# A change to a kernel

A Trainium2 kernel in raw Bass for eight cores. Each change is traced through the code before it is run; then its result is given, and at the end why.

## The inputs

From the reference program:

~~~python
kernel_name = 'mk_early_fusion_d1_tok_img2048_r4_c209aa'
~~~

The reference program's inputs, by name, type and shape, before any split over the cores:

~~~text
x: float32 [8, 192, 64, 2]
txt: float32 [8, 128, 512]
L0_tok_log_dt: float32 [192]
L0_tok_B_ri: float32 [192, 64, 2]
L0_tok_inv_A_real: float32 [192, 64]
L0_tok_A_imag: float32 [192, 64]
L0_attn_Wq: float32 [512, 512]
L0_attn_Wk: float32 [512, 128]
L0_attn_Wv: float32 [512, 128]
L0_attn_Wo: float32 [512, 512]
L0_ffn_w1: float32 [2048, 512]
L0_ffn_b1: float32 [2048]
L0_ffn_w2: float32 [512, 2048]
L0_ffn_b2: float32 [512]
~~~

## The kernel

This version passes the check below. Parts that the changes do not touch are left out, as marked.

~~~python
from contextlib import ExitStack
import numpy as np
import concourse.bass as bass
from concourse import mybir
from concourse.alu_op_type import AluOpType as ALU
ACT = mybir.ActivationFunctionType
AX = mybir.AxisListType
F32 = mybir.dt.float32
BF16 = mybir.dt.bfloat16
I32 = mybir.dt.int32
CORES = 8
P = 128
TOK, TXT, D = 192, 128, 512
SEQ = TOK + TXT
# ... lines 15 to 17 left out
HEADS, KV, DK = 32, 8, 16
GQ = HEADS // KV
PAIRS = DK // 2
INNER = 2048
KC = D // P
# ... lines 23 to 40 left out
def spread(ap, axis, n):
    ap = ap.unsqueeze(axis)
    shape = list(ap.shape)
    shape[axis] = n
    return ap.to_broadcast(shape)
class Chain:
    def __init__(self, engine, sem):
        self.engine, self.sem, self.k = engine, sem, 0
    def link(self, ins):
        self.k += 1
        ins.then_inc(self.sem, 1)
    def wait(self, step=None):
        self.engine.wait_ge(self.sem, self.k if step is None else step)
# ... lines 54 to 76 left out
def lay_out(x, txt, L0_tok_log_dt, L0_tok_B_ri, L0_tok_inv_A_real, L0_tok_A_imag, L0_attn_Wq, L0_attn_Wk, L0_attn_Wv, L0_attn_Wo,
# ... lines 78 to 86 left out
    by_groups = lambda w: arr(w).reshape(KC, 2, GQ, DK, D).transpose(0, 2, 1, 3, 4).reshape(D, D)
# ... lines 88 to 90 left out
    same = {
        "rope": rope, "consts": consts, "padding": padding, "wq": split(L0_attn_Wq), "wk": split(L0_attn_Wk),
        "wv": blocks(L0_attn_Wv, KC), "wo": blocks(by_groups(L0_attn_Wo), KC),
        "w1": blocks(arr(L0_ffn_w1).T, KC), "w2": blocks(arr(L0_ffn_w2).T, IC),
        "b1": np.ascontiguousarray(arr(L0_ffn_b1)), "b2": np.ascontiguousarray(arr(L0_ffn_b2)),
    }
    maps = []
    for core in range(CORES):
        own = {"ssm": np.ascontiguousarray(np.stack(shared + parts(arr(x)[core]), axis=1)), "txt": np.ascontiguousarray(arr(txt)[core])}
        maps.append({**same, **own})
    return maps
MAGNITUDE = 0x7FFFFFFF
def state_space(nc, env, ssm_in, X, heads):
    with ExitStack() as ctx:
        sb = lambda n, s, d=F32: ctx.enter_context(nc.sbuf_tensor(n, s, d))
        sem = lambda n: ctx.enter_context(nc.semaphore(n))
# ... lines 107 to 113 left out
        S = {n: small[:, j, :] for j, n in enumerate(single)} | {n: wide[:, j] for j, n in enumerate(pairs)}
# ... lines 115 to 128 left out
        UNITS = ((0, 10), (10, 20), (20, 30), (30, 32))
# ... lines 130 to 132 left out
        s_raw, s_coefs, s_quarter, s_dve = sem("s_ssm_rates_in"), sem("s_ssm_coefs_in"), sem("s_quarter"), sem("s_ssm_dve")
        s_ex, s_rate, s_arate, s_exp, s_turns, s_blocks = (sem(n) for n in ("s_decay", "s_rate", "s_log_decay", "s_small_exp", "s_turns", "s_block_turns"))
        s_magv, s_magw, s_xv, s_rv, s_wv, s_av, s_sv = (sem(n) for n in ("s_mag_v", "s_mag_w", "s_steps_v", "s_rounded_v", "s_wrapped_v", "s_abs_v", "s_sines_v"))
        s_xw, s_rw, s_ww, s_aw, s_sw = (sem(n) for n in ("s_steps_w", "s_rounded_w", "s_wrapped_w", "s_abs_w", "s_sines_w"))
        s_coefph, s_coefsin, s_v, s_w = sem("s_coef_phase"), sem("s_coef_sines"), sem("s_v_ready"), sem("s_w_ready")
        s_kmm, s_kact, s_kdve, s_kturn, s_kx = (sem(n) for n in ("s_k_ready", "s_k_copied_act", "s_k_copied_dve", "s_k_turned", "s_k_rows"))
# ... lines 139 to 164 left out
        def _(act):
# ... lines 166 to 176 left out
            go(S["E1"], S["AR"], ACT.Exp).then_inc(s_exp, 1)
            go(S["TH"], S["AR"], ACT.Tanh, scale=0.5).then_inc(s_exp, 1)
# ... lines 179 to 216 left out
        def _(dve):
# ... lines 218 to 228 left out
            two = lambda x: spread(g(x), 1, 2)
# ... lines 230 to 334 left out
            dve.wait_ge(s_exp, 2)
# ... lines 336 to 361 left out
            by = lambda j: spread(S["Q"][:, j], 1, 2 * NW)
# ... lines 363 to 420 left out
class Heads:
    ROWS = 3 * DK
    def __init__(self, nc, sb, sem, k_rows, q_rows, padding):
        self.nc, self.padding = nc, padding
        self.q = sb("heads_q", [P, HEADS, SEQ], BF16)
        self.k = sb("heads_k", [P, KV, SEQ], BF16)
        self.s_fill = sem("s_heads_filled")
        self.s_in = [sem(f"s_heads_in{u}") for u in range(3)]
        self.s_stored = [sem(f"s_parts_stored{u}") for u in range(3)]
        self.rows = (KV * PAIRS, P, P)
        self.scratch = [k_rows, q_rows[0:HEADS // 2], q_rows[HEADS // 2:HEADS]]
    def fill(self, engine):
        zeros, ones = self.padding[0:1, :], self.padding[1:2, 0:KV * SEQ // 2]
        fills = ((self.k[32:64, :, :], ones), (self.k[64:P, :, :], zeros[:, 0:KV * SEQ // 2]), (self.q[32:P, :, :], zeros))
# ... lines 435 to 437 left out
    def more(self, sb):
        self.v = sb("heads_v", [P, 2, KV, 2 * DK])
        self.v_last = sb("heads_v_last", [P, KV, 2 * DK])
# ... lines 441 to 449 left out
        both, high = (dst[DK:3 * DK], dst[0:DK]) if u == 0 else (dst[0:2 * DK], dst[2 * DK:3 * DK])
        engine.dma_start(both, rows).then_inc(self.s_in[u], 16)
        engine.dma_start(high, rows[0:DK]).then_inc(self.s_in[u], 16)
def project(nc, env, heads, X, signs):
    with ExitStack() as ctx:
        sb = lambda n, s, d=F32: ctx.enter_context(nc.sbuf_tensor(n, s, d))
        sem = lambda n: ctx.enter_context(nc.semaphore(n))
# ... lines 457 to 465 left out
        psV = ctx.enter_context(nc.psum_tensor("psV", [P, NT, KV, DK], F32))
        s_ln, s_var, s_rstd, s_z, s_zt, s_zout = (sem(n) for n in ("s_ln1", "s_ln1_var", "s_ln1_rstd", "s_z", "s_z_turned", "s_z_out"))
        s_power, s_qk, s_v = (sem(n) for n in ("s_ln1_power", "s_qk", "s_v"))
        s_prod, s_rot, s_hi, s_lo = (sem(n) for n in ("s_rope_products", "s_rope_sums", "s_rope_hi", "s_rope_lo"))
        UNITS = ((KV * PAIRS, "wk", 0), (P, "wq", 0), (P, "wq", P))
# ... lines 471 to 533 left out
        @block.scalar
        def _(act):
            act.wait_ge(env["s_consts"], 16)
            nc.scalar.copy(env["identb"][:, :], ident)
            nc.scalar.copy(env["maskb"][:, :], consts[:, P:MASKS])
            for k in (0, 2):
                act.wait_ge(s_zt, k + 1)
                nc.scalar.copy(zT[:, k, :], psT[k]).then_inc(s_zout, 1)
            for u, (rows, _, _) in enumerate(UNITS):
                for i in range(signs.DURING_PROJECTION[u]):
                    chunk = sum(signs.DURING_PROJECTION[:u]) + i
                    signs.sign(act, chunk)
                    signs.size(act, chunk)
                for eo in range(2):
                    act.wait_ge(s_rot, 2 * u + eo + 1)
                    nc.scalar.copy(parts[0:rows, u, 0, eo], rot[0:rows, u % 2, eo]).then_inc(s_hi, 1)
            nc.scalar.activation(warm[:, :], ident[:, 0:1], ACT.Exp)
            act.wait_ge(s_v, 1)
            for odd in range(2):
                values = slice(DK * odd, DK * odd + DK)
                nc.scalar.copy(heads.v[:, :, odd::2, values], psV[:, 0:2, odd::2])
                nc.scalar.copy(heads.v_last[:, odd::2, values], psV[:, 2, odd::2])
        @block.tensor
        def _(pe):
            pe.wait_ge(env["s_attn_w"], 64)
            for _ in range(CLOCK):
                nc.tensor.matmul(psV[:, 0].rearrange("p g d -> p (g d)"), ident, consts[:, 0:KV * DK], start=True, stop=True)
            for t, (t0, r) in enumerate(TILES):
                pe.wait_ge(s_z, t + 1)
                for k in range(KC):
                    mm = nc.tensor.transpose(psT[k][:, t0:t0 + r], Z[0:r, t, k * P:(k + 1) * P], ident[0:r, 0:r])
                    if t == NT - 1:
                        mm.then_inc(s_zt, 1)
            pe.wait_ge(s_zout, KC)
            for u, (rows, name, c0) in enumerate(UNITS):
                if u == 2:
                    pe.wait_ge(s_prod, 4)
                if u == 0:
                    for k in range(KC):
                        for eo in range(2):
                            mm = nc.tensor.matmul(psE[0][eo * rows:(eo + 1) * rows, 0, 0:SEQ], env[name][:, k, eo, :], zT[:, k, :],
                                                  start=(k == 0), stop=(k == KC - 1))
                else:
                    for eo in range(2):
                        for k in range(KC):
                            mm = nc.tensor.matmul(psE[u % 2][:, eo, 0:SEQ], env[name][:, k, eo, c0:c0 + P], zT[:, k, :],
                                                  start=(k == 0), stop=(k == KC - 1))
                mm.then_inc(s_qk, 1)
            for t, (t0, r, p0) in enumerate(((0, P, 0), (P, P, 0), (2 * P, 64, 0), (2 * P, 64, 64))):
                for k in range(KC):
                    mm = nc.tensor.matmul(psV[p0:p0 + r, min(t, 2)].rearrange("p g d -> p (g d)"), zT[:, k, t0:t0 + r], env["wv"][:, k, :],
                                          start=(k == 0), stop=(k == KC - 1))
            mm.then_inc(s_v, 1)
def project_heads(nc, env, k, done=None, tiles=range(NT)):
    for t in tiles:
        t0, r = TILES[t]
        for p0 in range(0, P, r):
            mm = nc.tensor.matmul(env["banks"][t][p0:p0 + r, :], env["att"][:, k, t0:t0 + r], env["wo"][:, k, :], start=(k == 0), stop=(k == KC - 1))
        if done is not None:
            mm.then_inc(done, 1)
def attention(nc, env, heads, X, signs):
    with ExitStack() as ctx:
        sb = lambda n, s, d=F32: ctx.enter_context(nc.sbuf_tensor(n, s, d))
        sem = lambda n: ctx.enter_context(nc.semaphore(n))
        consts, maskb, identb = env["consts"], env["maskb"], env["identb"]
        hide, hide2, hideT, hideT2 = maskb[:, 0:P], maskb[:, P:P + 64], maskb[:, P + 64:2 * P + 64], maskb[:, 2 * P + 64:3 * P]
        q, kk = heads.q, heads.k
        lower, upper = consts[:, HALVES:HALVES + 1], consts[:, HALVES + 1:HALVES + 2]
        R, RM = heads.ROWS, heads.ROWS + 2
        mx, mx2 = sb("mx", [P, 2, HEADS]), sb("mx2", [P, HEADS // 2])
        mh, mh2 = sb("mh", [P, KV, 2, 2, GQ], BF16), sb("mh2", [P, KV, 2, 2], BF16)
        mT, mT2 = sb("mT", [2 * GQ, KV, 2 * P], BF16), sb("mT2", [GQ, KV, P], BF16)
        prob = sb("prob", [P, 2, 2 * GQ, 512])
        warm = sb("gelu_table", [P, 1])
        prob2 = sb("prob2", [P, KC, 4, 64])
        num, den, rden = sb("num", [P, SEQ]), sb("den", [P, SEQ]), sb("rden", [P, SEQ])
        odd_num, odd_den = sb("odd_num", [P, SEQ]), sb("odd_den", [P, SEQ])
        att = env["att"]
        RING, psM = NT, env["banks"]
        psS = [ctx.enter_context(nc.psum_tensor(f"psS{i}", [P, 512], F32)) for i in range(RING)]
# ... lines 614 to 619 stand in the diff
        UNITS, LATER = 5, SEQ - P
        uses, tiles, AHEAD = [], [], 3
        for g in range(-AHEAD, KV):
            m = g + AHEAD
            for unit in range(UNITS):
                if m < KV:
                    uses.append(("max", m, unit))
                if unit == 1 and 0 <= m - 1 < KV:
                    uses.append(("turn", m - 1))
            if g >= 0:
                tiles += [("head", GQ * g + h) for h in range(GQ)]
                if g % 2:
                    tiles.append(("last", g // 2))
        EVEN_WEIGHTED, ODD_WEIGHTED, ODD_PART, JOIN, IN_PLACE, INVERT, NORMALISE, PROJECT = 4, 0, 1, (1, 0), (1, 1), ((1, 2), (1, 3)), (1, 4), (0, 1, 2)
        TAIL = ["weighted", (1, 0), "in place", (1, 1), (2, 0), (3, 0)]
        SPANS = (slice(0, P), slice(P, SEQ))
        number = {what: n for n, what in enumerate(uses)}
        place = {what: n for n, what in enumerate(tiles)}
        @block.sync
        def _(sp):
            heads.load(sp, 2)
            for g in range(KV):
                sp.wait_ge(s_free, number[("turn", g)] + 1)
                rows = q[R:RM, GQ * g:GQ * g + GQ]
                sp.dma_start(rows[:, :, 0:2 * P], mT[:, g, :]).then_inc(s_mrow[g], 16)
                sp.dma_start(rows[:, :, 2 * P:SEQ].rearrange("r (u e) t -> r u e t", e=2), mT2[:, g, :].rearrange("p (e t) -> p e t", e=2)).then_inc(s_mrow[g], 16)
            b1_in, b2_in = env["bias_in"]
            sp.dma_start(env["b1"][:, :], b1_in.partition_broadcast(P)).then_inc(env["s_bias"], 16)
            sp.dma_start(env["b2"][:, :], b2_in.partition_broadcast(P)).then_inc(env["s_bias"], 16)
            for half in range(2):
                rows, c = slice(half * P // 2, (half + 1) * P // 2), half * INNER // 2
                sp.dma_start(env["b1_halves"][rows, :], b1_in[c:c + INNER // 2].partition_broadcast(P // 2)).then_inc(env["s_bias"], 16)
            for g in range(KV):
                sp.wait_ge(s_mrow[g], 32)
        @block.tensor
        def _(pe):
            def bank(*what):
                n = number[what]
                if n >= RING:
                    pe.wait_ge(s_free, n - RING + 1)
                return psM[n % RING]
            def score_bank(*what):
                n = place[what]
                if n >= RING:
                    pe.wait_ge(s_exp, n - RING + 1)
                return psS[n % RING]
            def maxima(g, unit):
                o = bank("max", g, unit)
                qr, k = q, kk
                head = GQ * g + 2 * ((unit - 1) % 2)
                if unit == 0:
                    for h in range(GQ):
                        nc.tensor.matmul(o[:, h * P:(h + 1) * P], qr[:, GQ * g + h, 0:P], k[:, g, 0:P], start=(h == 0), stop=False, skip_group_check=True)
                    mm = nc.tensor.matmul(o[:, :].rearrange("p (h k) -> p h k", h=GQ), identb[:, :], spread(hide, 1, GQ), start=False, stop=True, skip_group_check=True)
                elif unit < 3:
                    for h in range(2):
                        nc.tensor.matmul(o[:, h * 2 * P:(h + 1) * 2 * P], qr[:, head + h, P:2 * P], k[:, g, 0:2 * P], start=(h == 0), stop=False, skip_group_check=True)
                    mm = nc.tensor.matmul(o[:, :].rearrange("p (h k) -> p h k", h=2)[:, :, P:2 * P], identb[:, :], spread(hide, 1, 2), start=False, stop=True, skip_group_check=True)
                else:
                    nc.tensor.matmul(o[:, 2 * P:SEQ], identb[:, :], hide2, start=True, stop=False, skip_group_check=True)
                    for h in range(2):
                        mm = nc.tensor.matmul(o[64 * h:64 * h + 64, 0:SEQ], qr[:, head + h, 2 * P:SEQ], k[:, g, :], start=False, stop=(h == 1), skip_group_check=True)
                mm.then_inc(s_use, 1)
            def turn(g):
                pe.wait_ge(s_mh, 2 * g + 2)
                o = bank("turn", g)[:, :].bitcast(BF16)
                nc.tensor.transpose(o[0:GQ, 2 * P:3 * P], mh2[:, g].rearrange("p r u -> p (r u)"), identb[:, :])
                for t in range(2):
                    mm = nc.tensor.transpose(o[0:2 * GQ, t * P:(t + 1) * P], mh[:, g, t].rearrange("p r h -> p (r h)"), identb[:, :])
                mm.then_inc(s_use, 1)
            def scores(head):
                g = head // GQ
                if head % GQ == 0:
# ... lines 693 to 701 stand in the diff
                for j in range(4):
                    for h in range(2):
                        head = 2 * GQ * m + 2 * j + h
                        mm = nc.tensor.matmul(o[64 * h:64 * h + 64, j, :], kk[:, head // GQ, 2 * P:SEQ], q[:, head, 2 * P:SEQ],
                                              start=False, stop=(j == 3), skip_group_check=True)
# ... lines 707 to 713 stand in the diff
                for part in range(2):
                    c, cols = (slice(0, SEQ), slice(LATER, 512)) if part == 0 else (slice(P, SEQ), slice(0, LATER))
                    for h in range(GQ):
                        nc.tensor.matmul(o[32 * h:32 * h + 32, c], heads.v[:, part, g, :], prob[:, m % 2, GQ * odd + h, cols],
                                         start=(part == 0), stop=False, skip_group_check=True)
            def weighted_last(g):
                m, odd = g // 2, g % 2
                pe.wait_ge(s_exp, place[("last", m)] + 1)
                o = psW[odd]
                for h in range(GQ):
                    half = slice(64 * (h % 2), 64 * (h % 2) + 64)
                    mm = nc.tensor.matmul(o[32 * h:32 * h + 32, 2 * P:SEQ], heads.v_last[half, g, :], prob2[half, m, 2 * odd + h // 2, :],
                                          start=False, stop=True, skip_group_check=True)
                mm.then_inc(s_nd, 1)
            def sums_in_place(m):
                pe.wait_ge(s_den, m + 1)
                pe.wait_ge(s_odd, 2 * m + 2)
                nc.tensor.matmul(psW[1][:, 0:SEQ], heads.swap[:, :], den[:, :], start=True, stop=True).then_inc(s_swap, 1)
            for g in range(-AHEAD, KV):
                m = g + AHEAD
                if m == KV // 2:
                    pe.wait_ge(heads.s_in[2], 32)
                for unit in range(UNITS):
                    if m < KV:
                        maxima(m, unit)
                    if g >= 0 and unit < GQ:
                        scores(GQ * g + unit)
                    if unit == 1 and 0 <= m - 1 < KV:
                        turn(m - 1)
                    if unit == EVEN_WEIGHTED and g >= 0 and g % 2:
                        weighted(g - 1)
                    if unit == ODD_WEIGHTED and g >= 2 and g % 2 == 0:
                        weighted_last(g - 2)
                        weighted(g - 1)
                        weighted_last(g - 1)
                    if (g % 2, unit) == IN_PLACE and g >= 2:
                        sums_in_place(g // 2 - 1)
                    if unit in PROJECT and g == KV - 1:
                        pe.wait_ge(s_free, len(uses))
                        pe.wait_ge(s_att, 2)
                        project_heads(nc, env, 0, tiles=(PROJECT.index(unit),))
                if g >= 0 and g % 2:
                    last_scores(g // 2)
            for step in TAIL:
                if step == "weighted":
                    weighted(KV - 1)
                    for g in (KV - 2, KV - 1):
                        weighted_last(g)
                elif step == "in place":
                    sums_in_place(KC - 1)
                else:
                    k, t = step
                    pe.wait_ge(s_att, 2 * k + 1 if t == 0 else 2 * k + 2)
                    project_heads(nc, env, k, env["s_wo"] if k == KC - 1 else None, tiles=(t,))
        @block.scalar
        def _(act):
            first, EARLY = sum(signs.DURING_PROJECTION), 4
            LOAD_EVERY, MADE_AFTER = 4, (9, 11, 13, 15, 17, 18, 22, 30, 32, 35)
            assert first + EARLY + len(MADE_AFTER) // 2 == signs.BEFORE_LAYERS
            for i in range(signs.RING, first + EARLY):
                signs.load(act, i)
            for i in range(first, first + EARLY):
                signs.sign(act, i)
                signs.size(act, i)
            def odd_part(m):
                act.wait_ge(s_nd, 2 * m + 2)
                for n, (to, mask, read) in enumerate(((odd_den, lower, s_den), (odd_num, upper, s_num))):
                    if m:
                        act.wait_ge(read, m)
                    nc.scalar.activation(to[:, :], psW[1][:, 0:SEQ], ACT.Copy, scale=mask).then_inc(s_odd, 1)
            for n, (what, i) in enumerate(tiles):
                act.wait_ge(s_kk, n + 1)
                o = psS[n % RING]
                if what == "head":
                    g = i // GQ
                    if g >= 4 and i % (2 * GQ) == 0:
                        act.wait_ge(s_nd, g - 2)
                    nc.scalar.activation(prob[:, (g // 2) % 2, i % (2 * GQ), :], o[:, :], ACT.Exp, scale=DK ** -0.5).then_inc(s_exp, 1)
                else:
                    nc.scalar.activation(prob2[:, i].rearrange("p j t -> p (j t)"), o[:, 0:256], ACT.Exp, scale=DK ** -0.5).then_inc(s_exp, 1)
                if what == "head" and i // GQ >= 2 and i % (2 * GQ) == ODD_PART:
                    odd_part(i // (2 * GQ) - 1)
                chunk = first + EARLY + n // LOAD_EVERY
                if n % LOAD_EVERY == 0 and chunk < signs.CHUNKS:
                    signs.load(act, chunk)
                for j, after in enumerate(MADE_AFTER):
                    if after == n:
                        made = first + EARLY + j // 2
                        signs.size(act, made) if j % 2 else signs.sign(act, made)
            odd_part(KC - 1)
            act.wait_ge(s_exp, len(tiles))
            nc.scalar.activation(warm[:, :], consts[:, 0:1], ACT.Gelu)
        @block.vector
        def _(dve):
            ch = Chain(dve, s_split)
            def maxima(g, unit):
                n = number[("max", g, unit)]
                dve.wait_ge(s_use, n + 1)
                o, h = psM[n % RING], GQ * g + 2 * ((unit - 1) % 2)
                if unit == 0:
                    to, of = mx[:, 0, GQ * g:GQ * g + GQ], o[:, :].rearrange("p (h k) -> p h k", h=GQ)
                elif unit < 3:
                    to, of = mx[:, 1, h:h + 2], o[:, :].rearrange("p (h k) -> p h k", h=2)
                else:
                    to, of = mx2[:, h // 2:h // 2 + 1], o[:, 0:SEQ]
                done(nc.vector.tensor_reduce(to, of, AX.X, ALU.max, negate=True), n)
            def done(ins, n):
                ins.then_inc(s_free, 1)
            def turned(g):
                n = number[("turn", g)]
                dve.wait_ge(s_use, n + 1)
                o = psM[n % RING][:, :].bitcast(BF16)
                ch.link(nc.vector.tensor_copy(mT2[:, g, :], o[0:GQ, 2 * P:3 * P]))
                ch.wait()
                nc.vector.tensor_copy(mT[:, g, :], o[0:2 * GQ, 0:2 * P]).then_inc(s_free, 1)
            def join(m):
                stt = nc.vector.scalar_tensor_tensor
                even = psW[0][:, 0:SEQ]
                dve.wait_ge(s_nd, 2 * m + 1)
                dve.wait_ge(s_odd, 2 * m + 1)
                if m:
                    dve.wait_ge(s_swap, m)
                stt(out=den[:, :], in0=even, scalar=upper, in1=odd_den[:, :], op0=ALU.mult, op1=ALU.add).then_inc(s_den, 1)
                dve.wait_ge(s_odd, 2 * m + 2)
                if m:
                    dve.wait_ge(s_att, 2 * m)
                stt(out=num[:, :], in0=even, scalar=lower, in1=odd_num[:, :], op0=ALU.mult, op1=ALU.add).then_inc(s_num, 1)
            def invert(m, span):
                dve.wait_ge(s_swap, m + 1)
                c = SPANS[span]
                nc.vector.reciprocal(rden[:, c], psW[1][:, c]).then_inc(s_rden, 1)
            def normalise(m, span):
                dve.wait_ge(s_rden, 2 * m + span + 1)
                dve.wait_ge(s_num, m + 1)
                c = SPANS[span]
                nc.vector.tensor_tensor(att[:, m, c], num[:, c], rden[:, c], ALU.mult).then_inc(s_att, 1)
            for g in range(-AHEAD, KV):
                m = g + AHEAD
                for unit in range(UNITS):
                    if m < KV:
                        maxima(m, unit)
                    if unit == 1 and 0 <= m - 1 < KV:
                        turned(m - 1)
                    if g >= 2:
                        now = (g % 2, unit)
                        if now == JOIN:
                            join(g // 2 - 1)
                        if now in INVERT:
                            invert(g // 2 - 1, INVERT.index(now))
                        if now == NORMALISE:
                            for span in range(2):
                                normalise(g // 2 - 1, span)
            join(KC - 1)
            for span in range(2):
                invert(KC - 1, span)
# ... lines 869 to 875 stand in the diff
                nc.gpsimd.tensor_copy(mh2[:, g, 0, :], mx2[:, u]).then_inc(s_part, 1)
# ... lines 877 to 882 stand in the diff
    CHUNKS = 2 * D * INNER // (P * CHUNK)
    DURING_PROJECTION, BEFORE_LAYERS = (2, 1, 2), 14
    def __init__(self, nc, sb, sem, w1, w2):
        self.nc = nc
        self.w1, self.w2 = sb("w1_signs", [P, KC, INNER], BF16), sb("w2_signs", [P, IC, D], BF16)
        half = self.CHUNKS // 2
        self.stage, self.sizes = sb("w_stage", [P, self.RING, self.CHUNK]), sb("w_sizes", [P, 2, half])
        self.s_load = [sem(f"s_w_loaded{i}") for i in range(self.RING)]
        self.s_sign, self.s_size = sem("s_w_signs"), sem("s_w_sizes")
        flat = lambda w: w.rearrange("p k n -> p (k n)")
        columns = [slice(i * self.CHUNK, (i + 1) * self.CHUNK) for i in range(half)]
        self.sources = [flat(w)[:, c] for w in (w1, w2) for c in columns]
        self.places = [flat(w[:, :, :])[:, c] for w in (self.w1, self.w2) for c in columns]
    def load(self, engine, i):
        if i >= self.RING:
            engine.wait_ge(self.s_size, i - self.RING + 1)
        engine.dma_start(self.stage[:, i % self.RING, :], self.sources[i]).then_inc(self.s_load[i % self.RING], 16)
    def sign(self, act, i):
        act.wait_ge(self.s_load[i % self.RING], 16 * (i // self.RING + 1))
        self.nc.scalar.activation(self.places[i], self.stage[:, i % self.RING, :], ACT.Sign).then_inc(self.s_sign, 1)
    def size(self, act, i):
        act.wait_ge(self.s_sign, i + 1)
        w, half = self.stage[:, i % self.RING, :], self.CHUNKS // 2
        self.nc.scalar.activation(w, w, ACT.Abs, accum_out=self.sizes[:, i // half, i % half:i % half + 1]).then_inc(self.s_size, 1)
class Numbers:
    LN, RMS, QUANT, LEVELS = 1e-5, 1e-6, 1e-5, 127.0
    def __init__(self, nc, sb, sem):
        self.nc, self.s_fill = nc, sem("s_numbers")
        self.root, self.invert, self.sum_eps = (sb("number_" + n, [P, NT]) for n in ("root", "invert", "sum_eps"))
        self.ones = sb("ones", [P, P])
    def fill(self, pool):
        for a, value in ((self.root, -0.5), (self.invert, -1.0), (self.sum_eps, self.RMS * INNER), (self.ones, 1.0)):
            self.nc.gpsimd.memset(a[:, :], value).then_inc(self.s_fill, 1)
def feed_forward(nc, env, signs, X, out):
    QUARTERS = (4, 4, 2)
    FIRST = [sum(QUARTERS[:n]) for n in range(NT + 1)]
    TURNED_0, TURNED_INS = 16, ((0, 1), (1, 0))
    LARGEST_LAST = (0, 0)
    BY_POOL = 1
    TURN_IN = ((0, 2), (1, 0))
    INNER_PARTS = [(n, q) for n in range(NT) for q in range(QUARTERS[n])]
    OF_ROW = 1
    BY_VECTOR = {(2, 1): (2, 3)}
    TURNED, TURNED_LAST = {(1, 3): (0, 1)}, ()
    CLOCK = (2, 2)
    AHEAD = [2, 3, 4, 4, 6, 7, 8, 10, 10, 10]
    HALF_ROWS = P // 2
    OUT_COLUMNS = [slice(0, D)] * (NT - 1) + [slice(0, D // 2)]
    with ExitStack() as ctx:
        sb = lambda n, s, d=F32: ctx.enter_context(nc.sbuf_tensor(n, s, d))
        sem = lambda n: ctx.enter_context(nc.semaphore(n))
        ident, b1, b2, mv, numbers = env["consts"][:, 0:P], env["b1"], env["b2"], env["ln_mv"], env["numbers"]
        z, hb, y = sb("ffn_rows", [P, NT, D]), sb("ffn_residual", [P, NT, D]), sb("ffn_out", [P, NT, D])
        NORM, PEAK, STEP_SIZE, INVERSE, FACTOR, BASE = range(6)
        sc1, sc2, sg1, sg2 = sb("scales1", [P, 6, NT]), sb("scales2", [P, 6, NT]), sb("out_scale1", [P, NT]), sb("out_scale2", [P, NT])
        az, ag, ss = sb("largest1", [P, NT]), sb("largest2", [P, NT]), sb("square_sum", [P, NT])
        ag4, ss4 = sb("largest2_parts", [P, NT, max(QUARTERS)]), sb("square_sum_parts", [P, NT, max(QUARTERS)])
        own, other = sb("own_half", [P, 2]), sb("other_half", [P, 2])
        xq, gq = sb("xq", [P, NT, KC, P], BF16), sb("gq", [P, NT, IC, P], BF16)
        g, junk = sb("g", [P, NT, INNER]), sb("junk", [P, 512], BF16)
        total, wm = sb("w_total", [P, 2]), sb("w_mean", [P, 2])
        RING, psP = NT, env["banks"]
        psG = [bank[:, :].rearrange("p (k t) -> p k t", k=KC) for bank in psP]
        HRING = 4
        psH = [ctx.enter_context(nc.psum_tensor(f"psH{i}", [P, 512], F32)) for i in range(HRING)]
        psY = [ctx.enter_context(nc.psum_tensor("psY", [P, 512], F32)), psH[2], psH[3]]
        LAST_USE = [None] + [max(u for u in range(FIRST[NT]) if u % HRING == b) for b in (2, 3)]
        s_wo = env["s_wo"]
        (s_res, s_stat, s_mv, s_total, s_mean, s_means, s_center, s_minus, s_az, s_p, s_sc1, s_unit, s_q1, s_q1v, s_f1, s_pre, s_gelu, s_sq, s_agp, s_half, s_ag,
         s_peak, s_inverse, s_sc2, s_unit2, s_q2, s_q2v, s_turn, s_out_0, s_f2, s_hb, s_y, s_yst) = (
            sem(n) for n in ("s_rows", "s_statistics", "s_mean_variance", "s_w_total", "s_w_mean", "s_w_means", "s_centered", "s_minus_centered", "s_largest1", "s_scale_steps",
                             "s_scale1", "s_out_scale1", "s_q1", "s_q1_vector", "s_f1", "s_pre", "s_gelu", "s_sq", "s_largest2_parts", "s_halves", "s_largest2",
                             "s_peak", "s_inverse", "s_scale2", "s_out_scale2", "s_q2", "s_q2_vector", "s_turned", "s_turned_out", "s_f2", "s_hb", "s_y", "s_y_stored"))
        s_out = (s_out_0, sem("s_turned_out_vector"))
        turns = [("in", n, 0) for n in range(NT)] + [("inner", n, q) for n in range(NT) for q in range(QUARTERS[n])]
        number = {what: u for u, what in enumerate(turns)}
        by_vector = [("inner", 0, q) for parts in BY_VECTOR.values() for q in parts]
        copies, counts = {}, [0, 0]
        for what in turns:
            engine = int(what in by_vector)
# ... lines 963 to 976 left out
        def _(dve):
# ... lines 978 to 1010 left out
            def of_row(n):
                parts = QUARTERS[n]
                whole = n < NT - 1
                peak, squares = (ag[:, n:n + 1], ss[:, n:n + 1]) if whole else (own[:, 0:1], own[:, 1:2])
# ... lines 1015 to 1019 left out
                if not whole:
                    dve.wait_ge(s_half, 2)
                    nc.vector.tensor_copy(other[0:HALF_ROWS, :], own[HALF_ROWS:P, :]).then_inc(s_half, 1)
                    nc.vector.tensor_copy(other[HALF_ROWS:P, :], own[0:HALF_ROWS, :]).then_inc(s_half, 1)
                    dve.wait_ge(s_half, 4)
                    nc.vector.tensor_tensor(ag[:, n:n + 1], own[:, 0:1], other[:, 0:1], ALU.max).then_inc(s_ag, 1)
                    nc.vector.tensor_tensor(ss[:, n:n + 1], own[:, 1:2], other[:, 1:2], ALU.add).then_inc(s_ag, 1)
# ... lines 1027 to 1087 left out
        def _(pool):
            tt = nc.gpsimd.tensor_tensor
            ch = Chain(pool, s_p)
            def link(ins):
                ch.link(ins)
# ... lines 1093 to 1185 left out
        def _(pe):
# ... lines 1187 to 1258 left out
            for u, part in enumerate(INNER_PARTS):
                for ahead in INNER_PARTS[AHEAD[u - 1] if u else 0:AHEAD[u]]:
                    turn(*ahead)
                second_layer(*part)
def build(nc, ssm, txt, rope_in, consts_in, padding, wq, wk, wv, wo, w1, w2, b1, b2, out):
    with ExitStack() as ctx:
        sb = lambda n, s, d=F32: ctx.enter_context(nc.sbuf_tensor(n, s, d))
        sem = lambda n: ctx.enter_context(nc.semaphore(n))
        X = sb("X", [P, NT, D])
        consts, rope = sb("consts", [P, CONSTS]), sb("rope", [P, 4, SEQ])
        env = {"consts": consts, "rope": rope, "identb": sb("identb", [P, P], BF16), "maskb": sb("maskb", [P, MASKS - P], BF16)}
        for name, w in (("wq", wq), ("wk", wk), ("wv", wv), ("wo", wo)):
            env[name] = sb("sb_" + name, list(w.shape))
        for name in ("s_consts", "s_txt", "s_attn_w", "s_rope"):
            env[name] = sem(name)
        env["ln_stats"], env["ln_mv"] = sb("ln_stats", [P, NT, 6]), sb("ln_mv", [P, NT, 2])
        env["numbers"] = Numbers(nc, sb, sem)
# ... lines 1276 to 1286 left out
        heads = Heads(nc, sb, sem, nc.dram_tensor("k_rows", (KV, 2 * DK, SEQ), BF16).ap(), nc.dram_tensor("q_rows", (HEADS, 2 * DK, SEQ), BF16).ap(), padding)
        state_space(nc, env, ssm, X, heads)
        signs = Signs(nc, sb, sem, w1, w2)
# ... lines 1290 to 1292 left out
        env["s_bias"], env["s_wo"] = sem("s_bias"), sem("s_projected")
        env["bias_in"] = (b1, b2)
        with ExitStack() as of_heads:
            heads.more(lambda n, s, d=F32: of_heads.enter_context(nc.sbuf_tensor(n, s, d)))
# ... lines 1297 to 1311 left out
~~~

## The check

Each version is built for the chip and then run in the instruction-level simulator with its race detector on. The run must end, and the outputs must be finite and agree with the reference within bounds. A version can fail by a data race, a semaphore race, a deadlock, NaN or inf, wrong values, a read of memory that it has not written, or a refusal by the build. The simulator fills memory that was never written with NaN and refuses most reads of bytes that still belong to an earlier tile.

## Change 1, to the kernel above

~~~diff
--- before.py
+++ after.py
@@ -614,6 +614,7 @@
         psW = [ctx.enter_context(nc.psum_tensor(f"psW{i}", [P, 512], F32)) for i in range(2)]
         s_use, s_free, s_split, s_mh = sem("s_small_bank_full"), sem("s_small_bank_free"), sem("s_split"), sem("s_max_parts")
         s_mrow, s_kk, s_exp, s_part = [sem(f"s_max_rows{i}") for i in range(KV)], sem("s_scores"), sem("s_exp"), sem("s_max_high")
+        s_keep = sem("s_causal")
         s_nd, s_odd, s_den, s_num, s_swap, s_rden, s_att = (
             sem(n) for n in ("s_weighted", "s_odd_part", "s_den", "s_num", "s_den_in_place", "s_rden", "s_att"))
         block = ctx.enter_context(nc.Block())
@@ -693,9 +694,7 @@
                     pe.wait_ge(s_mrow[g], 32)
                 o = score_bank("head", head)
                 nc.tensor.matmul(o[:, 0:LATER], kk[:, g, P:2 * P], q[:, head, P:SEQ], start=True, stop=False, skip_group_check=True)
-                nc.tensor.matmul(o[:, LATER:512], kk[:, g, 0:P], q[:, head, :], start=False, stop=False, skip_group_check=True)
-                own = o[:, 0:2 * LATER].rearrange("p (t c) -> p t c", t=2)[:, :, 0:P]
-                nc.tensor.matmul(own, identb[:, :], spread(hideT, 1, 2), start=False, stop=True, skip_group_check=True).then_inc(s_kk, 1)
+                nc.tensor.matmul(o[:, LATER:512], kk[:, g, 0:P], q[:, head, :], start=False, stop=True, skip_group_check=True).then_inc(s_kk, 1)
             def last_scores(m):
                 o = score_bank("last", m)[:, 0:256].rearrange("p (j t) -> p j t", j=4)
                 nc.tensor.matmul(o, identb[:, :], spread(hideT2, 1, 4), start=True, stop=False, skip_group_check=True)
@@ -707,7 +706,7 @@
                 mm.then_inc(s_kk, 1)
             def weighted(g):
                 m, odd = g // 2, g % 2
-                pe.wait_ge(s_exp, place[("head", GQ * g + GQ - 1)] + 1)
+                pe.wait_ge(s_keep, GQ * g + GQ)
                 if m:
                     pe.wait_ge(s_rden, 2 * m) if odd else pe.wait_ge(s_num, m)
                 o = psW[odd]
@@ -869,7 +868,8 @@
                 normalise(KC - 1, span)
         @block.gpsimd
         def _(pool):
-            for g in range(KV):
+            select = nc.gpsimd.affine_select
+            def max_parts(g):
                 h, u = slice(GQ * g, GQ * g + GQ), slice(2 * g, 2 * g + 2)
                 pool.wait_ge(s_free, number[("max", g, UNITS - 1)] + 1)
                 nc.gpsimd.tensor_copy(mh[:, g, :, 0, :], mx[:, :, h]).then_inc(s_part, 1)
@@ -877,6 +877,18 @@
                 pool.wait_ge(s_part, 2 * g + 2)
                 nc.gpsimd.tensor_tensor(mh[:, g, :, 1, :], mx[:, :, h], mh[:, g, :, 0, :], ALU.subtract).then_inc(s_mh, 1)
                 nc.gpsimd.tensor_tensor(mh2[:, g, 1, :], mx2[:, u], mh2[:, g, 0, :], ALU.subtract).then_inc(s_mh, 1)
+            def causal(head):
+                pool.wait_ge(s_exp, place[("head", head)] + 1)
+                own = prob[:, (head // (2 * GQ)) % 2, head % (2 * GQ), 0:2 * LATER].rearrange("p (t c) -> p t c", t=2)[:, :, 0:P]
+                select(own, own, [[0, 2], [1, P]], ALU.is_ge, 0.0, base=0, channel_multiplier=-1).then_inc(s_keep, 1)
+            for g in range(-AHEAD, KV):
+                if g >= 0:
+                    for h in range(GQ - 1):
+                        causal(GQ * g + h)
+                if g + AHEAD < KV:
+                    max_parts(g + AHEAD)
+                if g >= 0:
+                    causal(GQ * g + GQ - 1)
 class Signs:
     CHUNK = 1024
     RING = 8
~~~

### Trace

1. The hunks in diff order.
- Hunk 1 adds one semaphore, `s_keep`.
- Hunk 2 drops the `identb` × `hideT` matmul from `scores` and moves `stop=True` and the `s_kk` increment to the second score matmul into psS.
- Hunk 3 makes `weighted(g)` wait on `s_keep >= GQ*g + GQ` in place of `s_exp`.
- Hunk 4 turns the Pool loop body into `max_parts(g)`.
- Hunk 5 adds `causal(head)`, an in-place `affine_select` on `prob`, and a Pool loop over g = -3..7 that interleaves three `causal` calls, `max_parts(g+3)`, and the fourth `causal`.

2. Geometry. LATER = 320-128 = 192. A score bank holds columns 0:192 (keys 128..255, queries 128..319) and 192:512 (keys 0..127, queries 0..319). The removed matmul covered columns 0:128 and 192:320, the two diagonal blocks. The new `own` is `prob[..., 0:384]` split as t=2, c=192 and cut to 0:128, so again columns 0:128 and 192:320. Both have key on the partition and query on the free axis.

3. Does the predicate keep the right half? The pattern `[[0, 2], [1, P]]` with `channel_multiplier=-1` and `base=0` gives c - p. `is_ge` keeps query >= key and fills the rest with 0.0. At p=0 the whole row stays; at p=127 only c=127 stays. The lines that make `hide` and `hideT` are left out, but `maxima` hides only the diagonal block for queries 128..255 and leaves keys 0..127 open. That fits a causal mask, and a zero after Exp equals a large negative before it. Keys 256..319 still go through `hideT2` in `last_scores`.

4. Does the unmasked score harm Exp? The maximum subtracted through rows R:RM comes from masked `maxima`, so a future key may sit above it and yield a value over 1. Overflow in fp32 needs 0.25·(s - max) near 88, a gap of about 355 in raw score. DK is 16 and the projections take the layer-normed rows, so such a gap would need large weights; their draw is not printed. The select replaces rather than multiplies, so a large finite value becomes 0. This remains a small open risk.

5. PSUM flags. The first score matmul has `start=True`, which clears the written bits of the whole bank. The second writes columns 192:512 with bits clear, so it overwrites. The columns are disjoint, and together they cover 0:512, so `o[:, :]` is fully written before Exp. TensorE completes matmuls in order, as the Trainium skill's TensorE page states, so `s_kk` on the second covers the first. Reuse of the bank still waits on `s_exp`.

6. Does `weighted` still see all of `prob`? It reads columns 192:512 and 0:192 of four slots. Columns 128:192 and 320:512 are written only by ACT. Pool's `wait_ge(s_exp, place[("head", head)] + 1)` precedes each select, so `s_keep >= 4g+4` implies Exp of heads 4g..4g+3 transitively. First: g=0 needs 4, from heads 0..3. Middle: g=3 needs 16. Last: g=7 needs 32, the total of eight groups of four. Only Pool increments `s_keep`, and each threshold takes every increment up to it from that one queue; an unfinished head cannot be replaced by another unless a later head of the next group finished earlier. Pool's queue is strict FIFO, with per-core progress in order on each of the eight cores; an instruction completes when all eight finish, so a later one cannot complete first.

7. Slot reuse in `prob`. Heads 16..23 overwrite slots of heads 0..7. ACT at head 16 (g=4) waits `s_nd >= 2`, incremented by `weighted_last(1)`, which PE issues after `weighted(1)` has waited `s_keep >= 8`. Pool's selects on heads 0..7 are therefore finished before ACT writes. Heads 24..31 wait `s_nd >= 4`, which follows `s_keep >= 16`. The new Pool writer is inside the old chain.

8. Deadlock, first trips. Pool runs g=-3,-2,-1 as `max_parts(0..2)` alone, as before. At g=0 it waits for Exp of heads 0..2. PE at g=0 issues `scores(0..2)` in units 0..2; `scores(0)` needs `s_mrow[0]`, which depends on `turn(0)` at g=-2, and `turn(2)` in unit 1 needs `s_mh >= 6`, given by `max_parts(2)` at Pool's g=-1. None of these needs a later Pool step. Then `max_parts(3)` needs `("max", 3, 4)`, issued by PE in unit 4 after `scores(3)`, whose psS bank needs only Exp of head 0.

9. Middle trip, g=4. PE unit 0 issues `scores(16)`, then `weighted(3)` with `s_keep >= 16`. Head 15 is the last Pool step of g=3, after `max_parts(6)`, whose maxima PE issued in unit 4 of g=3 before that unit's `weighted(2)`. `weighted(2)` needs `s_keep >= 12`, done at the end of Pool's g=2. `turn(6)` in unit 1 of g=4 needs `s_mh >= 14`, from that same `max_parts(6)`. DVE's `join(0)` and `invert(0)` at g=3 wait on PE work of g=2 and g=3 that precedes unit 4. No cycle appears.

10. ACT and the last trip. `odd_part(0)` after head 9 waits `s_nd >= 2`, from `weighted_last(1)` in PE's g=2 unit 0; that needs `s_keep >= 8`, hence Exp of head 7 and `max_parts(4)`, both earlier. From g=5 on `max_parts` stops, since g+3 >= 8. `turn(7)` at g=5 unit 1 needs `max_parts(7)`, made at Pool's g=4. The tail `weighted(7)` needs 32, and head 31 is Pool's last step. It also ensures that Pool has finished with `prob` before the projection ends.

11. Neighbours on Pool. `max_parts` keeps its `s_free` and `s_part` waits; the selects touch neither `mx`, `mh` nor `s_part`. Each select works on its own partitions, and consecutive selects use different `prob` slots, so the Q7 cores need no ordering between them. Its source and output are the same access pattern.

12. Legality. `prob` is an fp32 SBUF tensor, and Pool touches no PSUM here. The operand is 128 partitions with two free dims, dim 0 steps one row, and the two blocks stay inside the 512-column row. The skill does not describe `affine_select`'s argument order; the call passes output, input, pattern, comparison and fill, a coherent set. No SBUF is added, and one semaphore is.

13. Weighing. No race, cycle or wrong bound follows from the printed lines. The riskiest access is the in-place Pool write to `prob`, closed on the reader's side by `pe.wait_ge(s_keep, GQ * g + GQ)` and on the reuse side by `act.wait_ge(s_nd, g - 2)`. Residual risks are an Exp overflow above the diagonal and a build refusal of the select. The forecast is a pass.

Verdict before the run: it passes the check (chance of passing: 85 in 100).

### Result

The version passed the check. It also gave the right result on a Trainium2 chip.

## Why change 1 passed

A near version failed with a data race:

~~~text
RaceCondition: Serialization hazard (Pool instruction with Q7 core 4 reading SBUF partitions 64-79 then Pool instruction with Q7 core 0 reading SBUF partitions 64-79): the earlier instruction is Pool instruction #50 and engine Pool is only synchronized with Pool instructions through #47 when the current instruction issues; two Q7 cores both reading, or both writing, the same 16 SBUF partitions at the same time can corrupt data and hang the Pool engine (seen on trn2 hardware). Make the Pool engine wait for the earlier instruction's completion before it issues the current one.
Earlier instruction:
[cut]
~~~

From that version to this one:

~~~diff
--- before.py
+++ after.py
@@ -698,13 +698,14 @@
             def last_scores(m):
                 o = score_bank("last", m)[:, 0:256].rearrange("p (j t) -> p j t", j=4)
+                nc.tensor.matmul(o, identb[:, :], spread(hideT2, 1, 4), start=True, stop=False, skip_group_check=True)
                 for j in range(4):
                     for h in range(2):
                         head = 2 * GQ * m + 2 * j + h
                         mm = nc.tensor.matmul(o[64 * h:64 * h + 64, j, :], kk[:, head // GQ, 2 * P:SEQ], q[:, head, 2 * P:SEQ],
-                                              start=(j == 0), stop=(j == 3), skip_group_check=True)
+                                              start=False, stop=(j == 3), skip_group_check=True)
                 mm.then_inc(s_kk, 1)
             def weighted(g):
                 m, odd = g // 2, g % 2
-                pe.wait_ge(s_keep, place[("head", GQ * g + GQ - 1)] + 1)
+                pe.wait_ge(s_keep, GQ * g + GQ)
                 if m:
                     pe.wait_ge(s_rden, 2 * m) if odd else pe.wait_ge(s_num, m)
@@ -717,5 +718,5 @@
             def weighted_last(g):
                 m, odd = g // 2, g % 2
-                pe.wait_ge(s_keep, place[("last", m)] + 1)
+                pe.wait_ge(s_exp, place[("last", m)] + 1)
                 o = psW[odd]
                 for h in range(GQ):
@@ -881,10 +882,4 @@
                 own = prob[:, (head // (2 * GQ)) % 2, head % (2 * GQ), 0:2 * LATER].rearrange("p (t c) -> p t c", t=2)[:, :, 0:P]
                 select(own, own, [[0, 2], [1, P]], ALU.is_ge, 0.0, base=0, channel_multiplier=-1).then_inc(s_keep, 1)
-            def causal_last(m):
-                pool.wait_ge(s_exp, place[("last", m)] + 1)
-                for h in range(2):
-                    own = prob2[64 * h:64 * h + 64, m]
-                    ins = select(own, own, [[0, 4], [1, 64]], ALU.is_ge, 0.0, base=0, channel_multiplier=-1)
-                ins.then_inc(s_keep, 1)
             for g in range(-AHEAD, KV):
                 if g >= 0:
@@ -895,6 +890,4 @@
                 if g >= 0:
                     causal(GQ * g + GQ - 1)
-                    if g % 2:
-                        causal_last(g // 2)
 class Signs:
     CHUNK = 1024
~~~

The most fragile addition is the run of Pool instructions that no wait on a Pool completion separates (the selects wait only on `s_exp`): the `causal` selects stand next to the subtractions of `max_parts` and to each other. Consecutive Pool instructions are not a barrier between the Q7 cores, as the Trainium skill's GPSIMD page states. What keeps this legal is that every operand in that block starts at partition 0 and spans all 128: `own = prob[:, ...]`, `mx[:, :, h]`, `mh2[:, g, ...]`. Each core then stays on the same 16 partitions throughout.

The near version adds `causal_last`, with `own = prob2[64 * h:64 * h + 64, m]`. At h = 1 the operand starts at partition 64, so core 0 serves 64-79, which core 4 serves in any full-height instruction. The message names exactly that overlap. The pair is the preceding `causal(GQ * g + GQ - 1)` select and the h = 1 select, and the message's numbers fit: the `s_part` wait in `max_parts` covers its two copies, through #47, its two subtractions are #48 and #49, and that select is #50. Pool waited there only on `s_exp`, an ACT count, so nothing covered Pool #50.

The deciding rule, that two cores must not both read the same 16 partitions unordered, comes from the message; cores are counted from the operand's start. The passing version has no `causal_last`, hence no half-height Pool operand here.

The trace in hindsight. The forecast was right, and the waits of steps 6 to 10 recount correctly. Steps 11 and 12 carried the Pool risk. Step 11 is false in "Each select works on its own partitions": every select spans all 128 partitions, and it is each core that keeps its own 16, because all operands start at 0. The other reason in step 11, that consecutive selects use different `prob` slots, does not settle it either: the hazard goes by partitions, and the near version's pair reads different tensors, `prob` and `prob2`. The trace noted the 128 partitions but never tied the start partition to the core map.

Step 3 rested on the left-out lines that make `hide` and `hideT`; step 4 on inputs whose draw is not printed; step 12 on a guessed argument order for `affine_select`. The pass settles these for the build and for the inputs run; overflow on other inputs is not run.

To carry over. To carry over: when work moves to Pool, compare the start partitions of neighbouring Pool operands: cores are counted from the operand's start, so a slice at partition 64 next to a full-height one, both read or both written, needs a wait or an explicit drain that covers the earlier Pool instruction's completion.
